# A change to a kernel

A Trainium2 kernel in raw Bass. Each change is traced through the code before it is run; then its result is given, and at the end why.

## The inputs

From the reference program:

~~~python
kernel_name = 'mk_adaln_d2_jaxref_r8_f9ac0c'
~~~

The reference program's inputs, by name, type and shape:

~~~text
L0_attn_J: float32 [4, 1024, 128]
L0_attn_W_Q: float32 [128, 128]
L0_attn_W_K: float32 [128, 128]
L0_attn_gamma: float32 [128]
L0_attn_beta: float32 [128]
L0_ffn_gate_w: float32 [8, 128]
L0_ffn_gate_b: float32 [8]
L0_ffn_w1: float32 [8, 128, 512]
L0_ffn_b1: float32 [8, 512]
L0_ffn_w2: float32 [8, 512, 128]
L0_ffn_b2: float32 [8, 128]
L0_c: float32 [4, 128]
L0_wmod: float32 [128, 768]
L1_attn_W_emb: float32 [2048, 128]
L1_attn_W_anchor: float32 [64, 64]
L1_attn_W_out: float32 [128, 1024]
L1_attn_b_out: float32 [128]
L1_ffn_w1_w: float32 [512, 128]
L1_ffn_w1_s: float32 [512]
L1_ffn_w2_w: float32 [512, 128]
L1_ffn_w2_s: float32 [512]
L1_ffn_h1_w: float32 [512, 512]
L1_ffn_h1_s: float32 [512]
L1_ffn_h2_w: float32 [512, 512]
L1_ffn_h2_s: float32 [512]
L1_ffn_w3_w: float32 [128, 512]
L1_ffn_w3_s: float32 [128]
L1_c: float32 [4, 128]
L1_wmod: float32 [128, 768]
~~~

## The kernel

This version passes the check below. Parts that the changes do not touch are left out, as marked.

~~~python
from contextlib import ExitStack
import concourse.bass as bass
from concourse import mybir
ALU = mybir.AluOpType
ACT = mybir.ActivationFunctionType
F32 = mybir.dt.float32
F32R = mybir.dt.float32r
I32 = mybir.dt.int32
U32 = mybir.dt.uint32
X = mybir.AxisListType.X
B, N, D = 4, 1024, 128
T = N // 128
G, GT = 2, 4
GW = GT * 128
E, HC = 8, 4
# ... lines 16 to 21 left out
NT = (B * N * TOP_K + E * (GW - 1)) // GW
# ... lines 23 to 37 left out
    def now(self, job, b):
        return self.sem, ((b + 1) * len(self.jobs) + self.at[job] + 1) * self.by
    def before(self, job, b):
        return self.sem, (b * len(self.jobs) + self.at[job] + 1) * self.by
    def raise_(self, job):
        assert self.jobs[self.raised % len(self.jobs)] == job, (job, self.jobs[self.raised % len(self.jobs)])
        self.raised += 1
        return self.sem, self.by
# ... lines 46 to 52 left out
    def raise_(self, job):
        assert self.jobs[self.raised] == job, (job, self.jobs[self.raised])
        self.raised += 1
        return self.sem, 1
def build(nc, ins, out):
    ctx = ExitStack()
    with ctx:
# ... lines 60 to 63 left out
        def f(ap):
            return ap.bitcast(F32)
# ... lines 66 to 107 left out
        LNS = ("L0a", "L0i", "L0b", "L1a", "L1b")
# ... lines 109 to 142 left out
        hTa = at("hTa", 48, [128, 2, G, GW], F32R)
# ... lines 144 to 152 left out
        zeros = at("zeros", 54, [128, GT, 128])
# ... lines 154 to 167 left out
        xs = at("xs", 80, [128, 3, GT, 128])
        ysb = at("ysb", 86, [128, 2, GT, 128])
# ... lines 170 to 178 left out
        hn = at("hn", 56, [128, T, 128])
# ... lines 180 to 184 left out
        ps = ctx.enter_context(nc.psum_tensor("ps", [128, 8, 512], F32))
# ... lines 186 to 189 left out
        gs2, ts, cs, bs, tiles_ = range(G), range(T), range(HC), range(B), range(NT)
        bgs = [(b, g) for b in bs for g in gs2]
# ... lines 192 to 232 left out
        out_stored = [[sem(f"out_stored{i}{g}") for g in gs2] for i in range(2)]
        gathered = [sem(f"gathered{g}") for g in gs2]
        pe_res = Events(sem("pe_res"), [("A", 0), ("h3T", 0), ("A", 1), ("h3T", 1), ("F", 0), ("F", 1)])
        pe_h2T = Events(sem("pe_h2T"), gs2)
# ... lines 237 to 241 left out
        pe_fin = Events(sem("pe_fin"), ["s"] + [("C", j) for j in range(4)] + [("O", g) for g in gs2])
        def ffn_jobs(g, part):
            if part == "ab":
                return [(g, k, c) for c in cs for k in "ab"]
            return [(g, part)] if part == "y" else [(g, part, c) for c in cs]
# ... lines 247 to 250 left out
        act_hi = Events(sem("act_hi"), [(g, c) for g in gs2 for c in cs])
        act_y0 = Events(sem("act_y0"), gs2)
        act_hT = Events(sem("act_hT"), gs2)
# ... lines 254 to 258 left out
        act_h3T = Events(sem("act_h3T"), gs2)
# ... lines 260 to 262 left out
        for k in ("L1a", "L1b"):
            for n, d in (("dve_var", var), ("dve_norm", norm), ("pool_rs", root)):
                ev = Events(sem(f"{n}_{k}"), gs2)
                d[k] = ev
        ln_events = [*var.values(), *norm.values(), *root.values()]
        dve_comb = Events(sem("dve_comb"), gs2)
        dve_hT = Events(sem("dve_hT"), [("ffn", 0), ("ffn", 1)])
        dve_hTa = Events(sem("dve_hTa"), gs2)
        dve_split = Events(sem("dve_split"), [(g, p, c) for g, p in hidden_order for c in cs])
        dve_res = Events(sem("dve_res"), [(p, g) for p in "AF" for g in gs2])
# ... lines 273 to 279 left out
        dve_prod = Events(sem("dve_prod"), [(g, c) for g in gs2 for c in cs])
        pool_mul = Events(sem("pool_mul"), gs2)
        pool_h = Events(sem("pool_h"), gs2)
# ... lines 283 to 298 left out
        def _(sp):
# ... lines 300 to 327 left out
            load(disp[DUMMY:DUMMY + GW, :].rearrange("(p i) d -> p i d", i=GT), zeros[:, :, :], l_dummy)
# ... lines 329 to 344 left out
            for e in range(E):
                sp.reg_load(row, padrow[0:1, e:e + 1])
                load(disp[bass.ds(sp.snap(row), GW), :].rearrange("(p i) d -> p i d", i=GT), zeros[:, :, :], l_pad)
# ... lines 348 to 351 left out
            def tile_rows(j):
                sp.reg_load(row, xbase[0:1, j:j + 1])
                load(xs[:, j % 3], disp[bass.ds(sp.snap(row), GW), :].rearrange("(p i) d -> p i d", i=GT), m_x[j % 3])
            def store_y(j):
                sp.wait_ge(*md_y.done(j))
                load(ydisp[j * GW:(j + 1) * GW, :].rearrange("(p i) d -> p i d", i=GT), ysb[:, j % 2], y_stored[j % 2])
# ... lines 358 to 378 left out
            for b in bs:
                for g in gs2:
                    sp.wait_ge(*dve_res.now(("F", g), b))
                    load(by_tile(out[b])[:, g * GT:(g + 1) * GT, :], xb[:, b % 2, g * GT:(g + 1) * GT, :],
                         out_stored[b % 2][g])
            for i in range(2):
                for g in gs2:
                    sp.wait_ge(out_stored[i][g], 16 * B // 2)
        @block.gpsimd
        def _(pool):
# ... lines 389 to 397 left out
            gp.affine_select(out=tri_f[:, :], in_=ones_f[:, :], compare_op=ALU.is_gt, fill=0.0, base=0,
                             pattern=[[1, 128]], channel_multiplier=-1).then_inc(u_pool, 1)
            for base in (0, -H):
                v = oh_f[:, :].rearrange("p (h a) -> p h a", h=H)
                gp.affine_select(out=v, in_=v, compare_op=ALU.not_equal, fill=1.0, base=base,
                                 pattern=[[-1, H], [0, A]], channel_multiplier=1).then_inc(u_pool, 1)
                pool.wait_ge(u_pool, 8 if base == 0 else 9)
            gp.memset(zeros[:, :, :], 0.0).then_inc(u_pool, 1)
            def rstd(k, b):
                pool.wait_ge(*dve_var[k].done(b))
                gp.tensor_tensor(rs[k][:, b % 2, :], ve[k][:, :], neghalf[:, :], ALU.pow)\
                    .then_inc(*pool_rs[k].raise_(b))
            def scatter(b, part):
                pool.wait_ge(*act_h1.done((b, 1)))
                pool.wait_ge(*dve_pos.done(b))
                for t in part:
                    for k in range(TOP_K):
                        gp.indirect_dma_start(disp, bass.IndirectOffsetOnAxis(pos[:, b, k, t:t + 1].bitcast(U32), 0),
                                              h1[:, b % 2, t, :], None).then_inc(scattered[b], 16)
            rstd("L0a", 0)
            for r in range(B + 3):
                if 0 <= r - 3:
                    scatter(r - 3, range(3, 5))
                if 0 <= r - 1 < B:
                    rstd("L0i", r - 1)
                if 0 <= r - 3:
                    scatter(r - 3, range(5, 7))
                if r + 1 < B:
                    rstd("L0a", r + 1)
                if 0 <= r - 3:
                    scatter(r - 3, range(7, T))
                if 0 <= r - 1 < B:
# ... lines 430 to 439 stand in the diff
                            .then_inc(gathered[g], 16)
            def rstd1(k, g, b):
                pool.wait_ge(*var[k].now(g, b))
                gp.tensor_tensor(rs[k][:, 0, g * GT:(g + 1) * GT], ve[k][:, g * GT:(g + 1) * GT], neghalf[:, 0:GT],
                                 ALU.pow).then_inc(*root[k].raise_(g))
            def modulate(g, b):
                pool.wait_ge(*norm["L1a"].now(g, b))
                h = hn[:, g * GT:(g + 1) * GT, :]
                gp.tensor_tensor(h, h, over_tiles(R_C1A1, b, GT), ALU.mult).then_inc(*pool_mul.raise_(g))
                pool.wait_ge(*pool_mul.now(g, b))
                gp.tensor_tensor(h, h, over_tiles(R_SA1, b, GT), ALU.add).then_inc(*pool_h.raise_(g))
            def prepare(b):
                for g in gs2:
                    rstd1("L1a", g, b)
                    modulate(g, b)
# ... lines 455 to 463 stand in the diff
                asum = misc[:, :, :].rearrange("p a n -> p (a n)")
                gp.tensor_tensor(misc[:, :, :].rearrange("p k (h a) -> p (k h) a", a=A),
# ... lines 466 to 471 stand in the diff
                        pool.wait_ge(*pe_attnT.now((0, 1), b))
                    else:
                        pool.wait_ge(*pool_asum.now(t - 1, b))
                    gp.tensor_tensor(asum, asum, ring[:, 2 * (t % 2):2 * (t % 2) + 2, :]
                                     .rearrange("p a n -> p (a n)"), ALU.add).then_inc(*pool_asum.raise_(t))
                rstd1("L1b", 0, b)
                rstd1("L1b", 1, b)
                if more:
                    for g in gs2:
                        gather(b + 1, g)
                    prepare(b + 1)
        @block.scalar
        def _(act):
            sc = nc.scalar
            def copy(dst, src, scale=1.0):
                return sc.activation(dst, src, ACT.Copy, scale=scale)
            def load_table(func):
                sc.activation(unused[:, :], ones[:, :], func)
            def from_psum(bank, dst, ev, job, func=ACT.Copy, **kw):
                sc.activation(dst, ps[:, bank, :], func, **kw).then_inc(*ev.raise_(job))
            def expert_hi(q):
                act.wait_ge(l_w[q], 32)
                if q >= 2:
                    act.wait_ge(w_stored[q - 2], 16)
                copy(parts[q % 2][:, :, :, :, :].rearrange("p e w s n -> p w e s n")[:, :, :, 0, :], raw[q % 2][:, :, :, :])\
                    .then_inc(*w_hi.raise_(q))
            def normalize(k, src, dst, b, ev):
                act.wait_ge(*dve_nmr[k].done(b))
                for t in ts:
                    last = sc.activation(dst[:, t, :], src[:, t, :], ACT.Identity, scale=rs[k][:, b % 2, t:t + 1],
                                         bias=nmr[k][:, b % 2, t:t + 1])
                    if t % GT == GT - 1:
                        last.then_inc(*ev.raise_((b, t // GT)))
# ... lines 505 to 512 left out
            def h0T_out(b, g):
# ... lines 514 to 516 left out
                from_psum(0, h0T[:, b % 2, g, :], act_h0T, (b, g), ACT.Identity, scale=col(C1A0, b), bias=col(SA0, b))
            def h0_out(b, g):
# ... lines 519 to 521 left out
                from_psum(0, h0[:, g * GT:(g + 1) * GT, :].rearrange("p t d -> p (t d)"), act_h0, (b, g))
# ... lines 523 to 527 left out
            def h1T_out(b, g):
# ... lines 529 to 532 left out
                from_psum(6, h1T[:, b % 2, g, :], act_h1T, (b, g), ACT.Identity, scale=col(C1B0, b), bias=col(SB0, b))
            def h1_out(b, g):
# ... lines 535 to 537 left out
                from_psum(6, h1[:, b % 2, g * GT:(g + 1) * GT, :].rearrange("p t d -> p (t d)"), act_h1, (b, g))
# ... lines 539 to 550 left out
            for r in range(B + 2):
                b1_, b2_, b3_ = r, r - 1, r - 2
                s1, s2, s3, ahead = b1_ < B, 0 <= b2_ < B, b3_ >= 0, b1_ + 1 < B
                for g in gs2:
# ... lines 555 to 582 left out
            def x_hi(j):
# ... lines 584 to 586 left out
                from_psum(0, hT[:, j % 2, 0, :], ma_hi, j)
            def gelu(j, c):
                act.wait_ge(*mp_f.done((j, c)))
                if j:
                    act.wait_ge(*md_split.done((j - 1, c)))
                bias = b1sel[:, j, c:c + 1]
                if c in ACT_HI:
                    if j >= 2:
                        act.wait_ge(*mp_s.done(j - 2))
                    sc.activation(ring[:, c, :], ps[:, 2 + c, :], ACT.Gelu, bias=bias)
                    from_psum(2 + c, hid[:, j % 2, c, 0, :], ma_gelu, (j, c), ACT.Gelu, bias=bias)
                else:
                    from_psum(2 + c, ring[:, c, :], ma_gelu, (j, c), ACT.Gelu, bias=bias)
            def y_out(j):
                act.wait_ge(*mp_s.done(j))
                if j >= 2:
                    act.wait_ge(*mp_y.done(j - 2))
                from_psum(6 + j % 2, yT[:, j % 2, :], ma_y, j, ACT.Identity, bias=b2sel[:, j:j + 1], scale=1.0)
            load_table(ACT.Gelu)
            act.wait_ge(f_lo, 4)
            act.wait_ge(dve_meta, 1)
            x_hi(0)
            for j in range(NT + 2):
                if j >= 2:
                    y_out(j - 2)
                for c in cs:
                    if j < NT:
                        gelu(j, c)
                    if c == 2 and j + 1 < NT:
                        x_hi(j + 1)
            def gates_scaled(b, g):
                act.wait_ge(gathered[g], 16 * TOP_K * GT * (b + 1))
                for t in range(g * GT, (g + 1) * GT):
                    last = sc.activation(yb[:, 0, t, :], yb[:, 0, t, :], ACT.Copy, scale=wgt[:, b, 0, t:t + 1])
                last.then_inc(*act_y0.raise_(g))
# ... lines 622 to 628 stand in the diff
                for h in range(2):
                    act.wait_ge(*pe_attnT.now((t, h), b))
                    copy(attnT[:, 4 * h:4 * h + 4, t * 128:(t + 1) * 128],
                         ps[:, h, :].rearrange("p (k n) -> p k n", k=4)).then_inc(*act_attnT.raise_((t, h)))
            def hidden(g, part, b, midway=None):
                def rounded_product(c):
                    if c == 0:
                        act.wait_ge(*set_free[g, part][0].now(set_free[g, part][1], b))
                    act.wait_ge(*dve_prod.now((g, c), b))
                    copy(hid[:, sets[g, part], c, 0, :], ring[:, 2 * (c % 2) + 1, :]).then_inc(*act_hi.raise_((g, c)))
                for c in cs:
                    m = 2 * c if part == "ab" else {"h1": 8, "h2": 12}[part] + c
                    act.wait_ge(*pe_ffn.now((g, "a" if part == "ab" else part, c), b))
                    if part == "ab":
                        if c >= 2:
                            act.wait_ge(*dve_prod.now((g, c - 2), b))
                        else:
                            act.wait_ge(*(dve_split.now((0, "h2", 2 * c), b) if g else pe_fin.now(("C", 3), b)))
                        sc.activation(ring[:, 2 * (c % 2), :], ps[:, 2 + m % 4, :], ACT.Silu,
                                      scale=fs[:, c:c + 1]).then_inc(*act_ffn.raise_((g, part, c)))
                        if c:
                            rounded_product(c - 1)
                        if c == HC - 1:
                            rounded_product(c)
                    else:
                        act.wait_ge(*dve_split.now((g, "ab", 2 + c // 2) if part == "h1" else (g, "h1", c), b))
                        if c == 0:
                            act.wait_ge(*set_free[g, part][0].now(set_free[g, part][1], b))
                        s = HC * (2 if part == "h1" else 3) + c
                        sc.activation(ring[:, c, :], ps[:, 2 + m % 4, :], ACT.Gelu, scale=fs[:, s:s + 1])
                        sc.activation(hid[:, sets[g, part], c, 0, :], ps[:, 2 + m % 4, :], ACT.Gelu,
                                      scale=fs[:, s:s + 1]).then_inc(*act_ffn.raise_((g, part, c)))
                        if c == 1 and midway:
                            midway()
# ... lines 663 to 672 stand in the diff
                for t in range(T + 2):
                    if t < T:
                        act.wait_ge(*pe_maxT.now(t, b))
# ... lines 676 to 681 stand in the diff
                        act.wait_ge(*pe_attnT.now((T - 2, 1), b))
                        copy(ring[:, 0:2, :], ps[:, 6:8, :]).then_inc(*act_zs.raise_("z"))
                    if t >= 2:
                        attnT_out(t - 2, b)
                    if t < T:
                        act.wait_ge(*pe_shift.now(t, b))
                        if t >= 2:
                            act.wait_ge(*pe_attnT.now((t - 2, 1), b))
                            act.wait_ge(*(pool_asum.now(t - 2, b) if t > 2 else pool_attn0.now(0, b)))
                        else:
                            act.wait_ge(*dve_split.before((1, "h2", HC - 1), b))
                        e0 = 2 * (t % 2)
                        k0 = 2 + 2 * (t % 2)
                        sc.activation(ring[:, e0:e0 + 2, :], ps[:, k0:k0 + 2, :], ACT.Exp)\
                            .then_inc(*act_exp.raise_(t))
                for g in gs2:
                    act.wait_ge(*pe_fin.now(("O", g), b))
                    if g == 0:
                        act.wait_ge(*pe_res.before(("F", 1), b))
                    from_psum(2 + g, tmp[:, g, :], act_y, ("A", g), ACT.Identity, scale=col(GA1, b), bias=col(GABO, b))
                    if g == 0:
                        load_table(ACT.Silu)
                        act.wait_ge(*pe_res.now(("h3T", 0), b))
                        act.wait_ge(*pe_fin.now("s", b))
                        from_psum(0, misc[:, 0, :], act_h3T, 0, ACT.Identity, scale=col(C1B1, b), bias=col(SB1, b))
                hidden(0, "ab", b)
                load_table(ACT.Gelu)
                def modulated():
                    act.wait_ge(*pe_res.now(("h3T", 1), b))
                    from_psum(0, misc[:, 1, :], act_h3T, 1, ACT.Identity, scale=col(C1B1, b), bias=col(SB1, b))
                hidden(0, "h1", b, modulated)
                if more:
                    gates_scaled(b + 1, 0)
                hidden(0, "h2", b, (lambda: gates_scaled(b + 1, 1)) if more else None)
# ... lines 716 to 719 left out
                if more:
                    hT_attn(b + 1, 0)
                hidden(1, "h1", b)
                if more:
                    hT_attn(b + 1, 1)
# ... lines 725 to 727 left out
        def _(dve):
# ... lines 729 to 749 left out
            def split(own, dst_hi, dst_lo, src, ev, job):
                settle(own, v.tensor_copy(dst_hi, src))
                v.tensor_tensor(dst_lo, src, f(dst_hi), ALU.subtract).then_inc(*ev.raise_(job))
# ... lines 753 to 776 left out
            def jn(t, part):
                at_ = (t % 2) * 256 + part * 128
# ... lines 779 to 798 left out
            def choose(b):
# ... lines 800 to 805 left out
                for k, src in enumerate((gt, g2)):
# ... lines 807 to 810 left out
                    if k == 0:
# ... lines 812 to 815 left out
                        v.tensor_tensor(gap[:, :], best[:, 0, :], best[:, 2, :], ALU.subtract).then_inc(*dve_gap.raise_(b))
# ... lines 817 to 836 left out
            def plan_tiles():
# ... lines 838 to 854 left out
                settle(own, v.tensor_tensor(mten[:, 5, :], j_, mten[:, 3, :], ALU.subtract))
# ... lines 856 to 869 left out
            def y_positions():
                own = "rows"
                first_tile, n = mten[:, 1, 0:E], B * TOP_K * T
                settle(own, v.tensor_tensor(mcnt[:, :], first_tile, mten[:, 0, 0:E], ALU.subtract))
                settle(own, v.scalar_tensor_tensor(mcnt[:, :], mcnt[:, :], float(GW), erow[:, :], ALU.mult, ALU.subtract))
# ... lines 875 to 880 left out
            def remainders(q, i):
                dve.wait_ge(*w_hi.done(q))
                v.tensor_tensor(parts[q % 2][:, :, i, 1, :], raw[q % 2][:, i], f(parts[q % 2][:, :, i, 0, :]),
                                ALU.subtract).then_inc(w_lo[q], 1)
# ... lines 885 to 964 left out
            for i in range(4):
                w, at_, n = L1_PARTS[i]
                dve.wait_ge(*f_hi.done(i))
                v.tensor_tensor(w[:, 1, :], ffn_raw[:, at_:at_ + n], f(w[:, 0, :]), ALU.subtract).then_inc(f_lo, 1)
            dve.wait_ge(u_anch_hi, 1)
            v.tensor_tensor(anch[:, 1, :], a_raw[:, :], f(anch[:, 0, :]), ALU.subtract)\
# ... lines 971 to 980 left out
            def x_lo(j):
                dve.wait_ge(*ma_hi.done(j))
                v.tensor_tensor(hT[:, j % 2, 1, :], ps[:, 0, :], f(hT[:, j % 2, 0, :]), ALU.subtract)\
                    .then_inc(*md_lo.raise_(j))
            def split_expert(j, c):
# ... lines 986 to 989 left out
                if c in ACT_HI:
                    v.tensor_tensor(lo, ring[:, c, :], f(hi), ALU.subtract).then_inc(*md_split.raise_((j, c)))
# ... lines 992 to 1007 left out
            def combine(b, g):
                own, t_ = b, slice(g * GT, (g + 1) * GT)
                dve.wait_ge(*act_y0.now(g, b))
                for t in range(g * GT, (g + 1) * GT):
                    last = v.scalar_tensor_tensor(yb[:, 0, t, :], yb[:, 1, t, :], wgt[:, b, 1, t:t + 1], yb[:, 0, t, :],
                                                  ALU.mult, ALU.add)
                settle(own, last)
                settle(own, v.tensor_tensor(yb[:, 0, t_, :], yb[:, 0, t_, :], over_tiles(R_GB0, b, GT), ALU.mult))
                if b >= 2:
                    dve.wait_ge(out_stored[b % 2][g], 16 * (b // 2))
                v.tensor_tensor(xb[:, b % 2, t_, :], yb[:, 0, t_, :], xa[:, b, t_, :], ALU.add)\
                    .then_inc(*dve_comb.raise_(g))
                dve.wait_ge(*dve_comb.now(g, b))
                stats_of("L1a", g, b)
            def stats_of(k, g, b):
                v.memset(pad[:, :], 0.0)
                norm_stats(b, k, g * GT, [xb[:, b % 2, t, :] for t in range(g * GT, (g + 1) * GT)])\
                    .then_inc(*var[k].raise_(g))
            def normalized(k, g, b):
                dve.wait_ge(*root[k].now(g, b))
                for i in range(GT):
                    t = g * GT + i
                    dst = hn[:, t, :] if k == "L1a" else misc[:, g, i * 128:(i + 1) * 128]
                    last = v.tensor_scalar(dst, xb[:, b % 2, t, :], mv[k][:, t, 0:1], rs[k][:, 0, t:t + 1],
                                           ALU.subtract, ALU.mult)
                last.then_inc(*norm[k].raise_(g))
            def residual(p, g, bank, b):
                x_ = xb[:, b % 2, g * GT:(g + 1) * GT, :]
                dve.wait_ge(*pe_res.now((p, g), b))
                v.tensor_tensor(x_, x_, ps[:, bank, :].rearrange("p (t d) -> p t d", t=GT), ALU.add)\
                    .then_inc(*dve_res.raise_((p, g)))
                if p == "A":
                    dve.wait_ge(*dve_res.now((p, g), b))
# ... lines 1041 to 1047 stand in the diff
                if g == 0:
                    dve.wait_ge(*pe_ffn.before((1, "b", HC - 1), b))
                split(b, hT[:, 0, g, :], hT[:, 1, g, :], misc[:, g, :], dve_hT, ("ffn", g))
            def neg_max(t, b):
                dve.wait_ge(*pe_logits.now(t, b))
                k0, i = 2 + 2 * (t % 2), t % 2
                if t >= 2:
                    dve.wait_ge(*dve_max.now(t - 2, b))
                settle(b, v.tensor_reduce(nmax[:, i, :], ps[:, k0:k0 + 2, :].rearrange("p k (h a) -> p (k h) a", a=A),
                                          X, ALU.max, negate=True))
                if t >= 2:
                    dve.wait_ge(*pe_maxT.now(t - 2, b))
                settle(b, v.tensor_copy(m32[:, i, 0:H], nmax[:, i, :]))
                v.tensor_tensor(m32[:, i, H:2 * H], nmax[:, i, :], f(m32[:, i, 0:H]), ALU.subtract)\
                    .then_inc(*dve_max.raise_(t))
            def exponentials(t):
                return ring[:, 2 * (t % 2):2 * (t % 2) + 2, :].rearrange("p k (h a) -> p (k h) a", a=A)
            def sums(t, b):
                dve.wait_ge(*act_exp.now(t, b))
                if t == 1:
                    dve.wait_ge(*pool_attn0.now(0, b))
                settle(b, v.tensor_reduce(lsum[:, :], exponentials(t), X, ALU.add))
                v.reciprocal(lrec[:, :], lsum[:, :]).then_inc(*dve_rec.raise_(t))
            def scaled(t, b):
                dve.wait_ge(*dve_rec.now(t, b))
                e = exponentials(t)
                v.tensor_tensor(e, e, lrec[:, :].unsqueeze(2).broadcast_to([128, H, A]), ALU.mult)\
                    .then_inc(*dve_attn.raise_(t))
            def hidden(g, part, b, midway=None):
                ev, job = set_free[g, part]
                dve.wait_ge(*ev.now(job, b))
                def remainder(c, slot):
                    s = sets[g, part]
                    v.tensor_tensor(hid[:, s, c, 1, :], ring[:, slot, :], f(hid[:, s, c, 0, :]), ALU.subtract)\
                        .then_inc(*dve_split.raise_((g, part, c)))
                def product_remainder(c):
                    dve.wait_ge(*act_hi.now((g, c), b))
                    remainder(c, 2 * (c % 2) + 1)
                for c in cs:
                    dve.wait_ge(*act_ffn.now((g, part, c), b))
                    if part == "ab":
                        dve.wait_ge(*pe_ffn.now((g, "b", c), b))
                        if c >= 2:
                            dve.wait_ge(*dve_split.now((g, part, c - 2), b))
                        elif g:
                            dve.wait_ge(*dve_split.now((0, "h2", 2 * c + 1), b))
                        slot = 2 * (c % 2) + 1
                        v.scalar_tensor_tensor(ring[:, slot, :], ps[:, 2 + (2 * c + 1) % 4, :],
                                               fs[:, HC + c:HC + c + 1], ring[:, slot - 1, :], ALU.mult, ALU.mult)\
                            .then_inc(*dve_prod.raise_((g, c)))
                        if c:
                            product_remainder(c - 1)
                        if c == HC - 1:
                            product_remainder(c)
                    else:
# ... lines 1103 to 1121 stand in the diff
                for t in range(4, T + 1):
                    if t < T:
                        neg_max(t, b)
                    sums(t - 1, b)
                    scaled(t - 1, b)
                dve.wait_ge(*pe_fin.now("s", b))
                v.tensor_scalar(srec[:, 0, :], ps[:, 5, 0:AC], TINY, None, ALU.is_ge)
                v.tensor_scalar(srec[:, 1, :], ps[:, 5, 0:AC], TINY, None, ALU.max).then_inc(*dve_srec.raise_("s"))
                dve.wait_ge(*dve_srec.now("s", b))
                settle(b, v.reciprocal(srec[:, 2, :], srec[:, 1, :]))
                settle(b, v.tensor_tensor(srec[:, 2, :], srec[:, 2, :], srec[:, 0, :], ALU.mult))
                for j in range(4):
                    dve.wait_ge(*pe_fin.now(("C", j), b))
                    src = ps[:, 2 + j, :].rearrange("p (k n) -> p k n", k=2)
                    for half in range(2):
                        p = slice(64 * half, 64 * half + 64)
                        last = v.tensor_tensor(cmat[p, 2 * j:2 * j + 2, :], src[p, :, half * 128:half * 128 + 128],
                                               srec[p, 2, 2 * j:2 * j + 2].unsqueeze(2).broadcast_to([64, 2, 128]),
                                               ALU.mult)
                    last.then_inc(*dve_c.raise_(j))
                residual("A", 0, 1, b)
                normalized("L1b", 0, b)
                hT_ffn(0, b)
                residual("A", 1, 1, b)
                hidden(0, "ab", b)
                normalized("L1b", 1, b)
                hidden(0, "h1", b)
                hT_ffn(1, b)
                if more:
                    combine(b + 1, 0)
                hidden(0, "h2", b, (lambda: normalized("L1a", 0, b + 1)) if more else None)
                if more:
                    combine(b + 1, 1)
                hidden(1, "ab", b)
                if more:
                    normalized("L1a", 1, b + 1)
                    hT_attn(0, b + 1)
                hidden(1, "h1", b)
                residual("F", 0, 7, b)
                if more:
                    hT_attn(1, b + 1)
# ... lines 1163 to 1165 left out
        def _(pe):
            te = nc.tensor
            def transposes(bank, srcs, rows_=128):
                for i, s in enumerate(srcs):
                    last_ = te.transpose(ps[0:rows_, bank, i * 128:(i + 1) * 128], s, ident[:, :])
                return last_
# ... lines 1172 to 1177 left out
            def tiles(x, g):
                return [x[:, t, :] for t in range(g * GT, (g + 1) * GT)]
            def quarters(x):
                return [x[:, t * 128:(t + 1) * 128] for t in range(GT)]
            def z_transposed(b, g):
# ... lines 1183 to 1185 left out
                transposes(0, tiles(z[:, b % 2], g)).then_inc(*pe_zT.raise_((b, g)))
# ... lines 1187 to 1189 left out
            def gram(b):
                for g in gs2:
# ... lines 1192 to 1200 left out
            def jn(b):
                pe.wait_ge(*dve_pcat.done(b))
                for u in range(4):
                    if b:
                        pe.wait_ge(*dve_x1.done((b - 1, u)))
                    for i in range(2):
                        t = 2 * u + i
                        last = te.matmul(ps[:, 2 + u, i * 256:(i + 1) * 256],
                                         h0T[:, b % 2, t // GT, (t % GT) * 128:(t % GT + 1) * 128], pcat[:, b % 2, :],
                                         start=True, stop=True)
                    last.then_inc(*pe_jn.raise_((b, u)))
            def zb_transposed(b, g):
# ... lines 1213 to 1215 left out
                transposes(6, tiles(zb[:, b % 2], g)).then_inc(*pe_zbT.raise_((b, g)))
# ... lines 1217 to 1219 left out
            def gates(b):
# ... lines 1221 to 1223 left out
                for t in ts:
                    last = te.matmul(ps[:, 7, 256 + t * E:256 + (t + 1) * E],
                                     h1T[:, b % 2, t // GT, (t % GT) * 128:(t % GT + 1) * 128], gatew[:, :],
# ... lines 1227 to 1260 left out
            for r in range(B + 2):
# ... lines 1262 to 1269 left out
                for g in gs2:
# ... lines 1271 to 1291 left out
            for g in gs2:
# ... lines 1293 to 1307 left out
            def x_transposed(j):
# ... lines 1309 to 1311 left out
                transposes(0, [xs[:, j % 3, i, :] for i in range(GT)]).then_inc(*mp_x.raise_(j))
            def first_product(j):
                pe.wait_ge(*loaded(m_w, j))
                pe.wait_ge(*md_lo.done(j))
                for c in cs:
                    if j:
                        pe.wait_ge(*ma_gelu.done((j - 1, c)))
                    three(ps[:, 2 + c, :], lambda i: wbuf[:, j % 3, 0, i, c * 128:(c + 1) * 128], lambda i: hT[:, j % 2, i, :],
                          True, True).then_inc(*mp_f.raise_((j, c)))
            def second_product(j):
                if j >= 2:
                    pe.wait_ge(*ma_y.done(j - 2))
                for c in cs:
                    pe.wait_ge(*md_split.done((j, c)))
                    last_ = three(ps[:, 6 + j % 2, :], lambda i: wbuf[:, j % 3, 1, i, c * 128:(c + 1) * 128],
                                  lambda i: hid[:, j % 2, c, i, :], c == 0, c == HC - 1)
                last_.then_inc(*mp_s.raise_(j))
            def y_transposed(j):
                pe.wait_ge(*ma_y.done(j))
                if j:
                    pe.wait_ge(*md_y.done(j - 1))
                transposes(1, quarters(yT[:, j % 2, :])).then_inc(*mp_y.raise_(j))
            pe.wait_ge(u_anch_hi, 1)
            pe.wait_ge(u_vout, 2)
            x_transposed(0)
            for j in range(NT + 2):
                if j < NT:
                    first_product(j)
                if j + 1 < NT:
                    x_transposed(j + 1)
                if j >= 2:
                    y_transposed(j - 2)
                if 0 < j <= NT:
                    second_product(j - 1)
            def h2_transposed(g, b):
# ... lines 1347 to 1353 stand in the diff
                tok = slice((t % GT) * 128, (t % GT + 1) * 128)
                for h in range(2):
                    last_ = three(ps[:, 2 + 2 * (t % 2) + h, :], lambda i: hTa[:, i, t // GT, tok],
                                  lambda i: anch[:, i, h * 512:(h + 1) * 512], True, True)
# ... lines 1358 to 1364 stand in the diff
                transposes(1, [f(m32[:, t % 2, :])], 32).then_inc(*pe_maxT.raise_(t))
            def shift(t, b):
                pe.wait_ge(*act_maxT.now(t, b))
                for h in range(2):
                    last_ = te.matmul(ps[:, 2 + 2 * (t % 2) + h, :], mTs[:, :], onehot[:, h * 512:(h + 1) * 512],
                                      start=False, stop=True, skip_group_check=True)
                last_.then_inc(*pe_shift.raise_(t))
            def attention(t, h):
                return ring[:, 2 * (t % 2) + h, :] if t else misc[:, h, :]
            def gather(t, b):
                pe.wait_ge(*(dve_attn.now(t, b) if t else pool_attn0.now(0, b)))
                if t == 0:
                    pe.wait_ge(*dve_res.before(("F", 1), b))
                for h in range(2):
                    last_ = te.matmul(ps[:, 6 + h, :], hn[:, t, :], attention(t, h),
                                      start=t == 0, stop=t == T - 1)
                last_.then_inc(*pe_z.raise_(t))
            def attn_transposed(t, b):
                for h in range(2):
                    if t:
                        pe.wait_ge(*act_attnT.now((t - 1, h), b))
                    if h == 1 and t + 2 < T:
                        pe.wait_ge(*act_maxT.now(t + 2, b))
                    transposes(h, quarters(attention(t, h))).then_inc(*pe_attnT.raise_((t, h)))
            def outputs(g, ks, b):
                for k in ks:
                    if g == 0 and k % 2 == 0:
                        pe.wait_ge(*dve_c.now(k // 2, b))
                    last_ = te.matmul(ps[:, 2 + g, :], cmat[:, k, :], attnT[:, k, g * GW:(g + 1) * GW],
                                      start=k == 0, stop=k == AC - 1)
                if AC - 1 in ks:
# ... lines 1396 to 1427 left out
            def hidden_layer(g, part, w, src, src_set, base, b, all_, midway=None):
                for pair in range(2):
                    if pair and midway:
                        midway()
                    for kc in cs:
                        pe.wait_ge(*dve_split.now((g, src, kc), b))
                        for o in (2 * pair, 2 * pair + 1):
                            if kc == 0:
                                pe.wait_ge(*bank_read(g, base + o, b))
                            at_ = kc * 512 + o * 128
                            last_ = three(ps[:, 2 + (base + o) % 4, :], lambda i: w[:, i, at_:at_ + 128],
                                          lambda i: hid[:, src_set, kc, i, :], kc == 0, kc == HC - 1, all_)
                            if kc == HC - 1:
                                last_.then_inc(*pe_ffn.raise_((g, part, o)))
            def last_layer(g, src_set, b, all_):
                if g:
                    pe.wait_ge(*dve_res.now(("F", 0), b))
                else:
                    pe.wait_ge(*act_zs.now("z", b))
                for kc in cs:
                    pe.wait_ge(*dve_split.now((g, "h2", kc), b))
                    last_ = three(ps[:, 7, :], lambda i: fy[:, i, kc * 128:(kc + 1) * 128],
                                  lambda i: hid[:, src_set, kc, i, :], kc == 0, kc == HC - 1, all_)
                last_.then_inc(*pe_ffn.raise_((g, "y")))
            def ffn(b, more, all_):
                first_layer(0, b, all_)
                hidden_layer(0, "h1", fh1, "ab", 0, 8, b, all_, lambda: h3_transposed(1, b))
                hidden_layer(0, "h2", fh2, "h1", 1, 12, b, all_)
                first_layer(1, b, all_)
                if more:
                    h2_transposed(0, b + 1)
                hidden_layer(1, "h1", fh1, "ab", 1, 8, b, all_)
                residual_transposed("F", 0, 7, b)
                hidden_layer(1, "h2", fh2, "h1", 0, 12, b, all_, (lambda: h2_transposed(1, b + 1)) if more else None)
                if more:
                    logits(0, b + 1)
                last_layer(1, 1, b, all_)
                if more:
# ... lines 1466 to 1472 stand in the diff
                more = b + 1 < B
                max_transposed(0, b)
                shift(0, b)
                for t in range(T + 2):
                    if t >= 2:
# ... lines 1478 to 1483 stand in the diff
                        logits(t + 1, b)
                    if 0 < t < T:
                        shift(t, b)
                pe.wait_ge(*pool_asum.now(T - 1, b))
                asum = misc[:, :, :].rearrange("p a n -> p (a n)")
                for k in range(AC):
                    last = te.matmul(ps[:, 5, k:k + 1], asum[:, k * 128:(k + 1) * 128], ones[:, :], start=True, stop=True)
                last.then_inc(*pe_fin.raise_("s"))
                pe.wait_ge(*act_zs.now("z", b))
                zT = ring[:, 0:2, :].rearrange("p a n -> p (a n)")
                for j in range(4):
                    if j == 3:
                        pe.wait_ge(*dve_srec.now("s", b))
                    for k in range(2):
                        q = 2 * j + k
                        last = te.matmul(ps[:, 2 + j, k * 256:(k + 1) * 256], zT[:, q * 128:(q + 1) * 128],
                                         vout[:, q * 256:(q + 1) * 256], start=True, stop=True)
                    last.then_inc(*pe_fin.raise_(("C", j)))
                pe.wait_ge(*act_attnT.now((T - 1, 1), b))
                outputs(0, range(AC), b)
                outputs(1, range(1), b)
                residual_transposed("A", 0, 1, b)
                outputs(1, range(1, 7), b)
                h3_transposed(0, b)
                outputs(1, range(7, AC), b)
                residual_transposed("A", 1, 1, b)
                before = {ev: ev.raised for ev in every}
                with pe.If_eq(inexact, 0):
                    ffn(b, more, False)
                for ev, n in before.items():
                    ev.raised = n
# ... lines 1515 to 1555 left out
~~~

## The check

Each version is built for the chip and then run in the instruction-level simulator with its race detector on. The run must end, and the outputs must be finite and agree with the reference within bounds. A version can fail by a data race, a semaphore race, a deadlock, NaN or inf, wrong values, a read of memory that it has not written, or a refusal by the build. The simulator fills memory that was never written with NaN and refuses most reads of bytes that still belong to an earlier tile.

## Change 1, to the kernel above

~~~diff
--- before.py
+++ after.py
@@ -430,10 +430,10 @@
                     rstd("L0b", r - 1)
                 if 0 <= r - 2 < B:
                     scatter(r - 2, range(0, 3))
-            def gather(b, g):
+            def gather(b, g, part=range(GT)):
                 if b:
                     pool.wait_ge(*dve_comb.now(g, b - 1))
-                for t in range(g * GT, (g + 1) * GT):
+                for t in [g * GT + i for i in part]:
                     for k in range(TOP_K):
                         gp.indirect_dma_start(yb[:, k, t, :], None, ydisp,
                                               bass.IndirectOffsetOnAxis(ypos[:, b, k, t:t + 1].bitcast(U32), 0))\
@@ -455,9 +455,11 @@
             pool.wait_ge(dve_ypos, 1)
             pool.wait_ge(y_stored[0], 16 * ((NT + 1) // 2))
             pool.wait_ge(y_stored[1], 16 * (NT // 2))
-            for g in gs2:
-                gather(0, g)
-            prepare(0)
+            gather(0, 0)
+            gather(0, 1, range(0, 2))
+            rstd1("L1a", 0, 0)
+            modulate(0, 0)
+            gather(0, 1, range(2, GT))
             for b in bs:
                 more = b + 1 < B
                 pool.wait_ge(*dve_rec.now(0, b))
@@ -466,6 +468,9 @@
                                  ring[:, 0:2, :].rearrange("p k (h a) -> p (k h) a", a=A),
                                  lrec[:, :].unsqueeze(2).broadcast_to([128, H, A]), ALU.mult)\
                     .then_inc(*pool_attn0.raise_(0))
+                if b == 0:
+                    rstd1("L1a", 1, 0)
+                    modulate(1, 0)
                 for t in range(1, T):
                     pool.wait_ge(*dve_attn.now(t, b))
                     if t == 1:
@@ -622,7 +627,7 @@
             def hT_attn(b, g):
                 act.wait_ge(*pe_h2T.now(g, b))
                 act.wait_ge(*pe_logits.before(T - 1, b))
-                from_psum(g, hTa[:, 0, g, :], act_hT, g)
+                from_psum(g if b else 0, hTa[:, 0, g, :], act_hT, g)
             def attnT_out(t, b):
                 if t == 0:
                     act.wait_ge(*pe_ffn.before((1, "y"), b))
@@ -663,10 +668,8 @@
             def out_y(g, b):
                 act.wait_ge(*pe_ffn.now((g, "y"), b))
                 from_psum(7, tmp[:, g, :], act_y, ("F", g), ACT.Copy, scale=col(GBS3, b))
-            for g in gs2:
-                gates_scaled(0, g)
-            for g in gs2:
-                hT_attn(0, g)
+            gates_scaled(0, 0)
+            hT_attn(0, 0)
             for b in bs:
                 more = b + 1 < B
                 load_table(ACT.Exp)
@@ -676,6 +679,10 @@
                         if t >= 1:
                             act.wait_ge(*pe_shift.now(t - 1, b))
                         copy(mTs[:, :], ps[0:32, 1, 0:128]).then_inc(*act_maxT.raise_(t))
+                    if b == 0 and t == 1:
+                        gates_scaled(0, 1)
+                    if b == 0 and t == 2:
+                        hT_attn(0, 1)
                     if t == T + 1:
                         act.wait_ge(*pe_z.now(T - 1, b))
                         act.wait_ge(*pool_asum.now(T - 2, b))
@@ -1041,7 +1048,7 @@
                     stats_of("L1b", g, b)
             def hT_attn(g, b):
                 dve.wait_ge(*act_hT.now(g, b))
-                v.tensor_tensor(hTa[:, 1, g, :], ps[:, g, :], f(hTa[:, 0, g, :]), ALU.subtract)\
+                v.tensor_tensor(hTa[:, 1, g, :], ps[:, g if b else 0, :], f(hTa[:, 0, g, :]), ALU.subtract)\
                     .then_inc(*dve_hTa.raise_(g))
             def hT_ffn(g, b):
                 dve.wait_ge(*act_h3T.now(g, b))
@@ -1103,19 +1110,23 @@
                         remainder(c, c)
                         if c == 1 and midway:
                             midway()
-            for g in gs2:
-                combine(0, g)
-                normalized("L1a", g, 0)
-            for g in gs2:
-                hT_attn(g, 0)
+            combine(0, 0)
+            normalized("L1a", 0, 0)
+            hT_attn(0, 0)
             for b in bs:
                 more = b + 1 < B
                 neg_max(0, b)
                 neg_max(1, b)
                 sums(0, b)
+                if b == 0:
+                    combine(0, 1)
                 neg_max(2, b)
+                if b == 0:
+                    normalized("L1a", 1, 0)
                 sums(1, b)
                 scaled(1, b)
+                if b == 0:
+                    hT_attn(1, 0)
                 neg_max(3, b)
                 sums(2, b)
                 scaled(2, b)
@@ -1347,7 +1358,7 @@
                 pe.wait_ge(*pool_h.now(g, b))
                 if b:
                     pe.wait_ge(*(dve_res.now(("A", 1), b - 1) if g else act_h3T.now(1, b - 1)))
-                transposes(g, tiles(hn, g)).then_inc(*pe_h2T.raise_(g))
+                transposes(g if b else 0, tiles(hn, g)).then_inc(*pe_h2T.raise_(g))
             def logits(t, b):
                 pe.wait_ge(*dve_hTa.now(t // GT, b))
                 pe.wait_ge(*(act_exp.now(t - 2, b) if t >= 2 else act_ffn.before((1, "h2", 2 * t + 1), b)))
@@ -1358,7 +1369,7 @@
                 last_.then_inc(*pe_logits.raise_(t))
             def max_transposed(t, b):
                 pe.wait_ge(*dve_max.now(t, b))
-                if t == 0:
+                if t == 0 and b:
                     pe.wait_ge(*dve_hTa.now(1, b))
                 if t >= 3:
                     pe.wait_ge(*act_attnT.now((t - 3, 1), b))
@@ -1466,7 +1477,6 @@
                     logits(1, b + 1)
                 residual_transposed("F", 1, 7, b)
             h2_transposed(0, 0)
-            h2_transposed(1, 0)
             logits(0, 0)
             logits(1, 0)
             for b in bs:
@@ -1478,6 +1488,9 @@
                         gather(t - 2, b)
                     if 0 < t < T:
                         max_transposed(t, b)
+                    if b == 0 and t == 2:
+                        h2_transposed(1, 0)
+                        pe.wait_ge(*dve_hTa.now(1, 0))
                     if t >= 2:
                         attn_transposed(t - 2, b)
                     if 2 <= t + 1 < T:
~~~

### Trace

1. Hunks in order.
 - Pool `gather`: gains `part`; same `yb`, `ypos`, `gathered[g]`.
 - Pool prologue: `prepare(0)` is unrolled. Group 1's gather is cut in two around `rstd1("L1a", 0, 0)` and `modulate(0, 0)`.
 - Pool loop, b = 0: `rstd1("L1a", 1, 0)` and `modulate(1, 0)` after `pool_attn0`.
 - ACT `hT_attn`: bank `g if b else 0`.
 - ACT prologue keeps group 0 only; `gates_scaled(0, 1)` moves to t = 1 and `hT_attn(0, 1)` to t = 2.
 - DVE `hT_attn`: the same bank choice. `combine(0, 1)`, `normalized("L1a", 1, 0)` and `hT_attn(1, 0)` move between the early softmax steps.
 - PE: `h2_transposed` bank choice; `max_transposed(0)` waits on `dve_hTa(1)` only for b > 0; `h2_transposed(1, 0)` moves to t = 2, followed by a new wait on `dve_hTa.now(1, 0)`.

2. Gather counts. `[g * GT + i for i in part]` with g = 1 gives tiles 4, 5, then 6, 7. Each call issues 2 × TOP_K DMAs. The constants give TOP_K = 2 from the uses of `yb[:, 0]` and `yb[:, 1]`, so each half adds 4 × 16 = 64. ACT waits for `16 * TOP_K * GT * (b + 1)` = 128, the total of both halves. The Trainium skill warns that an intermediate DMA count says nothing about which bytes landed; this wait is for the whole sum, so all eight DMAs have landed. Later calls use the default `range(GT)` and keep their counts.

3. Raise orders. `Events.raise_` asserts the job order. Group 0 still precedes group 1 on `pe_h2T`, `act_y0`, `act_hT`, `dve_hTa`, `dve_comb`, `pool_mul`, `pool_h` and the three L1a events. Each of those is raised by one engine, and b = 1 starts after both. No assertion trips and no wait value has a second meaning.

4. Is there a cycle in the prologue? Pool gathers group 0 and half of group 1, then waits `var` (0). ACT scales after `gathered[0]`, DVE runs `combine(0, 0)`, Pool makes `rs`, DVE normalizes, Pool modulates and raises `pool_h(0)`. PE transposes into bank 0, ACT copies, DVE subtracts and raises `dve_hTa(0)`. None of these needs tiles 6 or 7. PE then does `logits(0)` and `logits(1)`; both have t // GT = 0 and read only group 0 of `hTa`.

5. First softmax trips.
 - DVE: `neg_max(0)`, `neg_max(1)`, then `sums(0)` waiting `act_exp(0)`.
 - PE: `max_transposed(0)`, `shift(0)`; at t = 1 `max_transposed(1)`, `logits(2)` (needs `act_exp(0)`), `shift(1)` (needs `act_maxT(1)`).
 - ACT: t = 0 copies `mTs` and exponentiates. At t = 1 it raises `act_maxT(1)` before `gates_scaled(0, 1)`, so PE is not held back.
 - DVE `combine(0, 1)` waits `act_y0(1)`, which depends only on `gathered[1]` and on `pe_maxT(1)`, whose source `dve_max(1)` is already raised. It proceeds.

6. Does `normalized("L1a", 1, 0)` block? It needs `root(1)`. Pool reaches that `rstd1` after `dve_rec(0)`, raised in `sums(0)`, and after `var(1)`, raised by `combine(0, 1)`; both are earlier on DVE. `neg_max(2)` lies between and needs `pe_logits(2)`, issued by PE at t = 1 with its inputs met, and `pe_maxT(0)`. So `dve_max(2)` is raised. `norm(1)` then frees `modulate(1, 0)`, and `pool_h(1)` follows.

7. Trip t = 2.
 - PE: `gather(0)` has `pool_attn0`; `max_transposed(2)` has `dve_max(2)`; `h2_transposed(1, 0)` has `pool_h(1)`; then it sits on `dve_hTa(1)`.
 - ACT: exp(1) needs only `pe_shift(1)`. At t = 2 it copies `mTs`, raises `act_maxT(2)`, then `hT_attn(0, 1)` takes `pe_h2T(1)`.
 - DVE: `sums(1)` needs `act_exp(1)`, which precedes ACT's t = 2; `scaled(1)`; then `hT_attn(1, 0)` gets `act_hT(1)`.
 PE is released, `attn_transposed(0)` runs, and its wait on `act_maxT(2)` is already met. `logits(3)` has `act_exp(1)`, feeding DVE's `neg_max(3)`. No engine waits on a later item of its own chain.

8. PSUM bank 0, b = 0. The Trainium skill says any two engines on one bank and quadrant at once collide. `h2_transposed(1, 0)` overwrites bank 0 after PE has met `dve_hTa(0)` in `logits(0)`; that DVE read itself waited on `act_hT(0)`, so both readers are finished. The next writer, `attn_transposed(0)` with h = 0, has no `act_attnT` wait at t = 0. Could it overwrite while ACT or DVE still reads group 1? `pe.wait_ge(*dve_hTa.now(1, 0))` stands directly in front.

9. PSUM bank 1, b = 0, with the removed wait. That wait guarded group 1's transposes in bank 1, which now go to bank 0. The prior user of bank 1 is `y_transposed`, read towards `md_y`; the stores wait on `md_y`, Pool waits on both `y_stored`, and the gather leads through ACT and DVE to `dve_max(0)`. `max_transposed(1)` follows `act_maxT(0)` through `shift(0)`, (2) follows `act_maxT(1)`, and `attn_transposed(0)` h = 1 follows `act_maxT(2)`. For b > 0 banks and wait are unchanged.

10. SBUF. `modulate(1, 0)` and `normalized` write `hn` tiles 4 to 7 while PE's `gather(0)` reads tile 0: disjoint. The first read of tile 4 by `gather(4)` is at t = 6. `hTa[:, :, 1]` is first read on PE by `logits(4)` at t = 3, behind `dve_hTa(1)`. `hTa` spans 48 to 56 KiB and covers `zeros` at 54; `zeros` serves only the early fills of `disp`, and its overwrite is now later. `lrec`: `sums(1)` still waits `pool_attn0`.

11. Does `yb`, now live longer, share bytes with `ring` or `misc`? Its placement is left out. In later trips `yb` holds b + 1 while the FFN writes `ring`, and `gather(b + 1, ·)` may land before `normalized("L1b", 1, b)` writes `misc`. The existing overlap needs them separate.

12. Operands and tables. Pool still touches SBUF only; the moved ACT work uses Copy, which the Trainium skill lists in every table set. L1a statistics keep the order combine 0, normalize 0, combine 1, normalize 1, so `pad`, `mv` and `ve` are reused as before.

13. Weighing: no fault was found. The riskiest new access is group 1's transpose through bank 0 amid the softmax pipeline; `dve_hTa(0)` closes it before and the added `dve_hTa.now(1, 0)` closes it after. The remaining doubt is in unseen placements. The forecast is a pass.

Verdict before the run: it passes the check (chance of passing: 87 in 100).

### Result

The version passed the check. It also gave the right result on a Trainium2 chip.

## Why change 1 passed

A near version deadlocked:

~~~text
DeadlockException: Deadlock detected!
simulate(): machine quiescent with 16 timeline(s) still parked — deadlock:
  core 0 I-1065: parked on SemWait { wait: SyncWait { sync_type: semaphore, id: 223, ant_name: Some("dve_norm_L1a"), wait_mode: sem_ge_imm, wait_value: Some(4), wait_reg: None }, receive_overhead_ns: 35 }
  core 0 I-2098: parked on SemWait { wait: SyncWait { sync_type: semaphore, id: 206, ant_name: Some("pe_maxT"), wait_mode: sem_ge_imm, wait_value: Some(11), wait_reg: None }, receive_overhead_ns: 4 }
[cut]
~~~

From that version to this one:

~~~diff
--- before.py
+++ after.py
@@ -461,6 +461,4 @@
             modulate(0, 0)
             gather(0, 1, range(2, GT))
-            rstd1("L1a", 1, 0)
-            modulate(1, 0)
             for b in bs:
                 more = b + 1 < B
@@ -471,4 +469,7 @@
                                  lrec[:, :].unsqueeze(2).broadcast_to([128, H, A]), ALU.mult)\
                     .then_inc(*pool_attn0.raise_(0))
+                if b == 0:
+                    rstd1("L1a", 1, 0)
+                    modulate(1, 0)
                 for t in range(1, T):
                     pool.wait_ge(*dve_attn.now(t, b))
@@ -1121,8 +1122,9 @@
                     combine(0, 1)
                 neg_max(2, b)
+                if b == 0:
+                    normalized("L1a", 1, 0)
                 sums(1, b)
                 scaled(1, b)
                 if b == 0:
-                    normalized("L1a", 1, 0)
                     hT_attn(1, 0)
                 neg_max(3, b)
~~~

The place most easily broken is the mutual wait between Pool and DVE at the first softmax trips. DVE's `sums(1, b)` waits `pool_attn0.now(0, b)`, while Pool's `modulate(1, 0)` waits `norm["L1a"].now(1, 0)`. In this version Pool raises `pool_attn0` before `rstd1("L1a", 1, 0)` and `modulate(1, 0)`, and DVE issues `normalized("L1a", 1, 0)` before `sums(1, b)`.

The near version had both the other way round. Pool sat in `modulate(1, 0)` ahead of the loop, and DVE reached `normalized("L1a", 1, 0)` only after `sums(1, b)`. By the printed formula, `now(1, 0)` is 2 + 1 + 1 = 4, which matches the parked `dve_norm_L1a` wait. With `pool_attn0` never raised, PE stops in `gather(0, b)` at t = 2, before `max_transposed(2, b)`. `pe_maxT` at t = 2 is 8 + 2 + 1 = 11, the other parked wait, likely ACT's.

By the code, either move alone would cut this cycle (not run). The deciding rule comes from the code: an engine's stream is in order, so a raise placed behind a wait cannot serve whatever that wait depends on. The two parked waits that the message shows fit it.

The trace in hindsight. The forecast was right. Step 6 decided it: Pool reaches the second `rstd1` after `dve_rec(0)` and `var(1)`, and `normalized` follows `neg_max(2)`; step 10 names the `pool_attn0` wait.

Step 7, "exp(1) needs only `pe_shift(1)`", is false: for t < 2 ACT also waits `dve_split.before((1, "h2", HC - 1), b)`. Its account of `sums(1)` omits `pool_attn0`, the wait on which the near version stuck.

Step 5, "depends only on `gathered[1]` and on `pe_maxT(1)`", is false: ACT also passes `pe_shift(0)` and its t = 0 work first. Neither breaks the chain. Step 10 gives `gather(4)` at t = 6 as the first read of tile 4 of `hn` and passes over `h2_transposed(1, 0)`, which reads tiles 4 to 7 at t = 2; that read stands behind `pool_h(1)`, so the order holds.

The counts 64 and 128 hold. Step 11 rested on left-out placements and inference; the pass and the correct chip result settle that doubt for this version.

To carry over. When a prologue step is moved into a pipelined loop across engines, list for each moved wait which raises stand behind it on the same engine, and check that the awaited engine needs none of them before it can answer.
